# A change to a kernel

A Trainium2 kernel in raw Bass. Each change is traced through the code before it is run; then its result is given, and at the end why.

## The inputs

From the reference program:

~~~python
kernel_name = 'mk_adaln_ffn_d1_seqx_r2_b68b1d'
~~~

The reference program's inputs, by name, type and shape:

~~~text
x: float32 [8, 1024, 512]
cond_1024: float32 [8, 512]
L0_cond_base_layer: float32 [512, 512]
L0_cond_w1: float32 [512, 512]
L0_cond_b1: float32 [512]
L0_cond_w2: float32 [512, 8192]
L0_cond_b2: float32 [8192]
L0_cond_ln_g: float32 [512]
L0_cond_ln_b: float32 [512]
L0_ffn_weight: float32 [512, 512]
L0_ffn_bias: float32 [512]
~~~

## The kernel

This version passes the check below.

~~~python
import concourse.bass as bass
from concourse import mybir
from contextlib import ExitStack
B, T, D = 8, 1024, 512
RANK = 8
P = 128
KC = D // P
N = 512
HALVES = T // N
CHUNK = KC * N
SIDES = 2
SLICES = SIDES * RANK
WHOLE = [2, 5]
SPLIT = [n for n in range(SLICES) if n not in WHOLE]
BR = B * RANK
QUAD = 32
PER_STACK = QUAD // RANK
STACKS = B // PER_STACK
LN_EPS = 1e-5
FP8_MAX = 448.0
HALF_STEP = 8.0
KEEP_MASK = -16
TO_SMALLEST_STEP = 1.5 * 2.0 ** (23 - 9)
def adaln_ffn(nc, x, cond, base, w1, b1, w2, b2, ln_g, ln_b, w, bias, out):
    f32, f32r, bf16, i16 = mybir.dt.float32, mybir.dt.float32r, mybir.dt.bfloat16, mybir.dt.int16
    ALU, ACT, AX = mybir.AluOpType, mybir.ActivationFunctionType, mybir.AxisListType
    LAST = B - 1
    ctx = ExitStack()
    with ctx:
        def sb(name, shape, dt, scope=ctx):
            return scope.enter_context(nc.sbuf_tensor(name, shape, dt))
        def sem(name):
            return ctx.enter_context(nc.semaphore(name))
        y = sb("y", [P, B, KC, T], f32)
        w_q = sb("w_q", [P, KC, D], bf16)
        ident = sb("ident", [P, P], f32)
        ones_row = sb("ones_row", [1, P], f32)
        rank_mask = sb("rank_mask", [P, B], f32)
        b1_col = sb("b1_col", [P, KC], f32)
        g_col = sb("g_col", [P, KC], f32)
        lb_col = sb("lb_col", [P, KC], f32)
        bias_col = sb("bias_col", [P, KC], f32)
        tile_max = sb("tile_max", [P, 2 * B * HALVES], f32)
        part_max = sb("part_max", [P, 1], f32)
        w_part_max = sb("w_part_max", [P, 1], f32)
        w_max = sb("w_max", [P, 1], f32)
        all_max = sb("all_max", [1, 1], f32)
        sc = sb("sc", [P, 10], f32)
        w_scale, w_unscale, y_scale, unscale = (sc[:, n:n + 1] for n in (2, 3, 6, 8))
        w1_sb = y[:, LAST, 0:2, :].rearrange("p a (k n) -> p (a k) n", n=D)
        cond_sb = y[0:B, LAST, 2, 0:D]
        early = ExitStack()
        with early:
            h_spread = sb("h_spread", [P, KC, RANK, P], f32r, early)
            b2_sb = sb("b2_sb", [RANK, SIDES, D], f32, early)
            spread_b2 = sb("spread_b2", [RANK, B, RANK], f32, early)
            spread_rows = sb("spread_rows", [P, STACKS, P // QUAD, QUAD], f32, early)
            ae = sb("ae", [B, D], f32, early)
            bands = sb("bands", [P, P // QUAD, STACKS, PER_STACK], f32, early)
            h_whole = sb("h_whole", [P, KC, len(WHOLE), BR], f32, early)
            ln_stats = sb("ln_stats", [B, nc.vector.BN_STATS_DIM], f32, early)
            ln_mv = sb("ln_mv", [B, nc.vector.BN_AGGR_DIM], f32, early)
            ln_s = sb("ln_s", [B, 3], f32, early)
            ae_t = sb("ae_t", [P, KC, B], f32, early)
            h_t = sb("h_t", [P, KC, B], f32, early)
            h_hi = sb("h_hi", [P, KC, B], f32r, early)
        mid = ExitStack()
        with mid:
            layer_hi = sb("layer_hi", [P, KC, D], f32r, mid)
            layer_lo = sb("layer_lo", [P, KC, D], f32r, mid)
            layer_sum = [sb(f"layer_sum{g}", [P, KC, D // 2], f32, mid) for g in range(2)]
            products = layer_sum[0][:, :, :].rearrange("p (s a) n -> p s (a n)", s=SIDES)
            base_sb = sb("base_sb", [P, KC, D], f32, mid)
            a_stack = sb("a_stack", [P, STACKS, D], f32r, mid)
            b_stack = sb("b_stack", [P, STACKS, D], f32r, mid)
            a_own = sb("a_own", [P, D], f32r, mid)
            part_hi, part_lo = zip(*[[sb(f"part_{which}{n}", [P, KC, N], f32r, mid) for which in ("hi", "lo")]
                                     for n in range(2)])
        late = ExitStack()
        with late:
            scaled = sb("scaled", [P, 2, T], f32, late)
            ffn = [scaled[:, j // 2, T // 2 * (j % 2):T // 2 * (j % 2 + 1)].bitcast(bf16) for j in range(KC)]
            pattern = sb("pattern", [P, 2, 2 * T], i16, late)
            resid_a = sb("resid_a", [P, 3, 2, T], f32, late)
            head = sb("head", [P, N], f32, late)
            resid_b = sb("resid_b", [P, 2, 2, T], f32, late)
            y_q = [sb(f"y_q{n}", [P, KC, T], bf16, late) for n in range(2)]
        ps = ctx.enter_context(nc.psum_tensor("ps", [P, 8, N], f32))
        ps_t, ps_h = ps[:, 0, :], ps[:, 1, :]
        PRODUCT_BANK = 4
        FACTOR_BANK = (6, 2)
        ps_bcast, ps_row = ps[:, 4, 0:1], ps[0:1, 4, P:2 * P]
        cond_in = sem("cond_in")
        small_in = sem("small_in")
        w1_in = sem("w1_in")
        b2_in = sem("b2_in")
        base_in = sem("base_in")
        w_in = sem("w_in")
        w2_in = [sem(f"w2_in{n}") for n in range(4)]
        x_in = [sem(f"x_in{n}") for n in range(2)]
        x0_in = sem("x0_in")
        resid_in = [sem(f"resid_in{n}") for n in range(2)]
        consts = sem("consts")
        spread_steps = sem("spread_steps")
        own = sem("own")
        ln_var = sem("ln_var")
        ln_std = sem("ln_std")
        ae_ready = sem("ae_ready")
        ae_moved = sem("ae_moved")
        ae_t_ready = sem("ae_t_ready")
        h_sum = sem("h_sum")
        h_ready = sem("h_ready")
        spread_ready = sem("spread_ready")
        w2_hi = sem("w2_hi")
        w2_lo = sem("w2_lo")
        w2_used = sem("w2_used")
        product_kept = sem("product_kept")
        factor_mm = sem("factor_mm")
        stack_hi = sem("stack_hi")
        stack_lo = sem("stack_lo")
        spread_zero = sem("spread_zero")
        head_kept = sem("head_kept")
        base_ready = sem("base_ready")
        own_ready = sem("own_ready")
        layer_mm = sem("layer_mm")
        layer_summed = sem("layer_summed")
        layer_hi_ready = sem("layer_hi_ready")
        layer_lo_ready = sem("layer_lo_ready")
        x_hi = sem("x_hi")
        x_lo = sem("x_lo")
        y_mm = sem("y_mm")
        y_kept = sem("y_kept")
        y_maxed = sem("y_maxed")
        wait_carrier = sem("wait_carrier")
        w_part_ready = sem("w_part_ready")
        w_max_ready = sem("w_max_ready")
        w_scale_ready = sem("w_scale_ready")
        w_scaled = sem("w_scaled")
        w_steps = sem("w_steps")
        w_q_ready = sem("w_q_ready")
        max_steps = sem("max_steps")
        part_max_ready = sem("part_max_ready")
        max_row = sem("max_row")
        all_max_ready = sem("all_max_ready")
        max_bcast = sem("max_bcast")
        scale_ready = sem("scale_ready")
        unscale_ready = sem("unscale_ready")
        y_scaled = sem("y_scaled")
        q_rounded = sem("q_rounded")
        q_cut = sem("q_cut")
        q_ready = sem("q_ready")
        ffn_mm = sem("ffn_mm")
        ffn_ready = sem("ffn_ready")
        added = sem("added")
        stored = sem("stored")
        def high_half(ap):
            return ap.bitcast(i16).rearrange("p k (n two) -> p k n two", two=2)[:, :, :, 1]
        def w2_slice(n):
            return y[:, n // 2, 2 * (n % 2):2 * (n % 2) + 2, :].rearrange("p a (k n) -> p (a k) n", n=N)
        def w2_half(n, j):
            return w2_slice(n)[:, 2 * j:2 * j + 2, :]
        w_stage = y[:, LAST, 0:2, :]
        w_pattern = y[:, LAST, 2:3, :].rearrange("p a n -> p (a n)").bitcast(i16).rearrange("p (k n) -> p k n", k=2)
        def resid(t, h):
            if isinstance(t, int) and t == 0:
                return y[:, LAST, 2 * h:2 * h + 2, :]
            if isinstance(t, int) and 2 * t + h < 7:
                half = 2 * t + h - 2
                return resid_a[:, half, :, :] if half < 3 else resid_b[:, half - 3, :, :]
            return y[:, t - 3, 0:2, :] if h else y[:, t - 4, 2:4, :]
        A_DONE = 8
        block = ctx.enter_context(nc.Block())
        @block.sync
        def _(sp):
            sp.dma_start(cond_sb, cond).then_inc(cond_in, 16)
            sp.dma_start(w1_sb, w1).then_inc(w1_in, 16)
            for dst, src in ((g_col[:, :], ln_g), (lb_col[:, :], ln_b),
                             (b1_col[:, :], b1), (bias_col[:, :], bias)):
                sp.dma_start(dst, src).then_inc(small_in, 16)
            sp.dma_start(b2_sb[:, :, :], b2).then_inc(b2_in, 16)
            for n in range(4):
                sp.dma_start(w2_slice(n), w2[n]).then_inc(w2_in[n], 16)
            for n in range(4, SLICES):
                sp.wait_ge(w2_in[n % 4], 16 * (n // 4))
                if n == SLICES - 2:
                    sp.wait_ge(spread_ready, 1)
                sp.dma_start(w2_slice(n), w2[n]).then_inc(w2_in[n % 4], 16)
            sp.wait_ge(w2_used, 4)
            sp.dma_start(y[:, 0, :, 0:N], x[0, :, :, 0:N]).then_inc(x_in[0], 16)
            sp.wait_ge(w2_used, 2 * WHOLE[-1] + 2)
            sp.dma_start(base_sb[:, :, :], base).then_inc(base_in, 16)
            sp.dma_start(y[:, 0, :, N:T], x[0, :, :, N:T]).then_inc(x0_in, 16)
            def load_x(b, par, before):
                sp.wait_ge(w2_used, 4 * b + 4)
                if before is not None:
                    sp.wait_ge(x_in[par], before)
                sp.dma_start(y[:, b, :, :], x[b]).then_inc(x_in[par], 16)
            load_x(1, 1, None)
            sp.wait_ge(w2_used, 2 * SLICES)
            sp.dma_start(w_stage, w).then_inc(w_in, 16)
            for b in range(2, B):
                if b == LAST:
                    sp.wait_ge(w_q_ready, 1)
                load_x(b, b % 2, 16 * (b // 2))
            sp.wait_ge(layer_hi_ready, 2 * B)
            sp.wait_ge(layer_lo_ready, 2 * B)
            def load_resid(t, h):
                sp.dma_start(resid(t, h), x[t - 1, :, 2 * h:2 * h + 2, :]).then_inc(resid_in[t % 2], 16)
            load_resid(1, 0)
            load_resid(1, 1)
            load_resid(2, 0)
            sp.wait_ge(y_mm, 4 * LAST + 2)
            load_resid(2, 1)
            sp.wait_ge(resid_in[1], 32)
            load_resid(3, 0)
            for t in range(B):
                if t + 3 < B:
                    sp.wait_ge(q_rounded, KC * (t + 1) + 2)
                    load_resid(t + 3, 1)
                if t + 4 < B:
                    sp.wait_ge(q_rounded, KC * (t + 1) + 4)
                    sp.wait_ge(resid_in[t % 2], 16 * (t + 2 + t % 2))
                    load_resid(t + 4, 0)
                for h in range(2):
                    if t < B - 1:
                        sp.wait_ge(added, 4 * t + 2 * h + 2)
                        sp.dma_start(out[t - 1 if t else LAST, :, 2 * h:2 * h + 2, :], resid(t, h)).then_inc(stored, 16)
            for j in range(KC):
                sp.wait_ge(added, 4 * LAST + j + 1)
                sp.dma_start(out[LAST - 1, :, j, :], resid(LAST, j // 2)[:, j % 2, :]).then_inc(stored, 16)
            sp.wait_ge(stored, 16 * (2 * (B - 1) + KC))
        @block.gpsimd
        def _(pool):
            pool.memset(ident[:, :], 0.0).then_inc(consts, 1)
            pool.memset(ones_row[:, :], 1.0).then_inc(consts, 1)
            pool.memset(bands[:, :, :, :], 1.0).then_inc(consts, 1)
            pool.memset(spread_b2[:, :, :], 0.0).then_inc(spread_steps, 1)
            pool.memset(spread_rows[:, :, :, :], 0.0).then_inc(spread_steps, 1)
            pool.wait_ge(consts, 3)
            pool.affine_select(out=ident[:, :], in_=ident[:, :], compare_op=ALU.not_equal, fill=1.0, base=0,
                               pattern=[[-1, P]], channel_multiplier=1).then_inc(consts, 1)
            pool.memset(h_spread[:, :, :, :].bitcast(f32), 0.0).then_inc(spread_zero, 1)
            pool.memset(h_whole[:, :, :, :], 0.0).then_inc(spread_zero, 1)
            pool.affine_select(out=bands[:, :, :, :], in_=bands[:, :, :, :], compare_op=ALU.is_ge, fill=0.0,
                               base=0, pattern=[[-QUAD, P // QUAD], [0, STACKS], [-RANK, PER_STACK]],
                               channel_multiplier=1).then_inc(consts, 1)
            pool.wait_ge(consts, 5)
            pool.affine_select(out=bands[:, :, :, :], in_=bands[:, :, :, :], compare_op=ALU.is_ge, fill=0.0,
                               base=RANK - 1, pattern=[[QUAD, P // QUAD], [0, STACKS], [RANK, PER_STACK]],
                               channel_multiplier=-1).then_inc(consts, 1)
            pool.wait_ge(spread_steps, 2)
            pool.affine_select(out=spread_b2[:, :, :], in_=spread_b2[:, :, :], compare_op=ALU.not_equal, fill=1.0,
                               base=0, pattern=[[0, B], [-1, RANK]], channel_multiplier=1)\
                .then_inc(spread_steps, 1)
            for part in range(2):
                pool.wait_ge(spread_steps, 3 + part)
                pool.affine_select(out=spread_rows[:, :, :, :], in_=spread_rows[:, :, :, :],
                                   compare_op=ALU.not_equal, fill=1.0, base=-BR * part,
                                   pattern=[[-QUAD, STACKS], [0, P // QUAD], [-1, QUAD]], channel_multiplier=1)\
                    .then_inc(spread_steps, 1)
            pool.wait_ge(w_part_ready, 1)
            pool.partition_all_reduce(w_max[:, :], w_part_max[:, :], P, bass.bass_isa.ReduceOp.max)\
                .then_inc(w_max_ready, 1)
        @block.scalar
        def _(act):
            act.wait_ge(ln_var, 1)
            act.activation(ln_s[:, 1:2], ln_s[:, 0:1], ACT.Sqrt).then_inc(ln_std, 1)
            def split_w2(i):
                n = SPLIT[i]
                act.wait_ge(w2_in[n % 4], 16 * (n // 4 + 1))
                for j in range(2):
                    if i >= 2:
                        act.wait_ge(w2_used, 2 * SPLIT[i - 2] + j + 1)
                    act.activation(part_hi[i % 2][:, 2 * j:2 * j + 2, :], w2_half(n, j), ACT.Copy).then_inc(w2_hi, 1)
            for i in range(2):
                split_w2(i)
            for m in range(KC):
                act.wait_ge(h_sum, KC)
                act.activation(h_t[:, m, :], ps_h[:, B * m:B * (m + 1)], ACT.Gelu,
                               bias=b1_col[:, m:m + 1]).then_inc(h_ready, 1)
            def keep_product(s):
                act.wait_ge(w2_used, 2 * RANK * (s + 1))
                act.activation(products[:, s, :], ps[:, PRODUCT_BANK + s, :], ACT.Copy).then_inc(product_kept, 1)
            def split_x(b, h, par):
                if isinstance(b, int) and b == 0:
                    act.wait_ge(w2_used, 2 * (SLICES - 1 + h))
                else:
                    act.wait_ge(y_mm, 4 * b + 2 * h - 2)
                if isinstance(b, int) and b == 0 and h == 1:
                    act.wait_ge(x0_in, 16)
                else:
                    act.wait_ge(x_in[par], 16 * ((b + 2 - par) // 2) if isinstance(b, int) else 8 * (b - par) + 16)
                act.activation(part_hi[h][:, :, :], y[:, b, :, N * h:N * (h + 1)], ACT.Copy).then_inc(x_hi, 1)
            def keep_y(b, h, g, first_bank, waited=False):
                if not waited:
                    act.wait_ge(y_mm, 4 * b + 2 * h + g + 1)
                    if not isinstance(b, int):
                        act.sem_inc(wait_carrier, 1)
                bank = first_bank + 2 * g
                act.activation(y[:, b, 2 * g:2 * g + 2, N * h:N * (h + 1)], ps[:, bank:bank + 2, :],
                               ACT.Copy).then_inc(y_kept, 1)
            def split_layer(b, g):
                act.wait_ge(layer_summed, 2 * b + g + 1)
                if not (isinstance(b, int) and b == 0):
                    act.wait_ge(y_mm, 4 * b - 1 + g)
                act.activation(layer_hi[:, :, D // 2 * g:D // 2 * (g + 1)], layer_sum[g][:, :, :],
                               ACT.Copy).then_inc(layer_hi_ready, 1)
            def batch(b, par):
                split_x(b, 1, par)
                keep_y(b, 0, 0, 4 * par)
                split_x(b + 1, 0, 1 - par)
                keep_y(b, 0, 1, 4 * par, waited=True)
                for g in range(2):
                    split_layer(b + 1, g)
                    keep_y(b, 1, g, 4 * par, waited=True)
            for i in range(2, A_DONE):
                split_w2(i)
            keep_product(0)
            split_w2(A_DONE)
            act.wait_ge(factor_mm, STACKS)
            act.activation(a_stack[:, :, :], ps[:, FACTOR_BANK[0]:FACTOR_BANK[0] + STACKS, :], ACT.Copy)\
                .then_inc(stack_hi, 1)
            for i in range(A_DONE + 1, len(SPLIT)):
                split_w2(i)
            split_x(0, 0, 0)
            keep_product(1)
            for s in range(STACKS):
                act.wait_ge(factor_mm, STACKS + s + 1)
                act.activation(b_stack[:, s, :], ps[:, FACTOR_BANK[1] + s, :], ACT.Copy).then_inc(stack_hi, 1)
            for g in range(2):
                split_layer(0, g)
            batch(0, 0)
            act.wait_ge(w_scale_ready, 1)
            act.activation(w_stage, w_stage, ACT.Copy, scale=w_scale).then_inc(w_scaled, 1)
            with act.Fori(0, (B - 2) // 2) as i:
                batch(2 * i + 1, 1)
                batch(2 * i + 2, 0)
            split_x(LAST, 1, 1)
            act.wait_ge(y_maxed, 4 * LAST + 1)
            act.activation(head[:, :], ps[:, 4, :], ACT.Copy).then_inc(head_kept, 1)
            def scale_y(t, h):
                act.activation(y[:, t - 1, 2 * h:2 * h + 2, :], y[:, t - 1, 2 * h:2 * h + 2, :], ACT.Copy,
                               scale=y_scale).then_inc(y_scaled, 1)
            def finish_ffn(t, j):
                act.wait_ge(ffn_mm, (1, 3, 3, 4)[j] if isinstance(t, int) and t == 0 else 4 * t + j + 1)
                if not (isinstance(t, int) and t == 0):
                    act.wait_ge(added, 4 * t + j - 3)
                act.activation(ffn[j], ps[:, 2 * j:2 * j + 2, :].rearrange("p a n -> p (a n)"), ACT.Identity,
                               bias=bias_col[:, j:j + 1], scale=unscale).then_inc(ffn_ready, 1)
            def second(t, last=False):
                if isinstance(t, int) and t == 0:
                    for j in range(KC):
                        finish_ffn(t, j)
                    for h in range(2):
                        scale_y(t + 2, h)
                    return
                for h in range(2):
                    finish_ffn(t, 2 * h)
                    finish_ffn(t, 2 * h + 1)
                    if not last:
                        scale_y(t + 2, h)
            act.wait_ge(scale_ready, 1)
            act.wait_ge(head_kept, 1)
            act.wait_ge(y_kept, 4 * LAST)
            for c in range(KC):
                if c >= 2:
                    act.wait_ge(q_rounded, c - 1)
                act.activation(scaled[:, c % 2, 0:N], head[:, :] if c == 0 else ps[:, 4 + c, :], ACT.Copy,
                               scale=y_scale).then_inc(y_scaled, 1)
                act.activation(scaled[:, c % 2, N:T], ps[:, c, :], ACT.Copy, scale=y_scale).then_inc(y_scaled, 1)
            for h in range(2):
                scale_y(1, h)
            act.wait_ge(unscale_ready, 1)
            second(0)
            with act.Fori(1, B - 2) as t:
                second(t)
            second(B - 2, last=True)
            second(LAST, last=True)
        @block.vector
        def _(dve):
            count = [0]
            def then(instruction):
                count[0] += 1
                instruction.then_inc(own, 1)
                dve.wait_ge(own, count[0])
            dve.wait_ge(cond_in, 16)
            then(dve.bn_stats(out=ln_stats[:, :], in_=cond_sb))
            then(dve.bn_aggr(out=ln_mv[:, :], in_=ln_stats[:, :]))
            dve.tensor_scalar(ln_s[:, 0:1], ln_mv[:, 1:2], LN_EPS, None, ALU.add).then_inc(ln_var, 1)
            dve.wait_ge(ln_std, 1)
            then(dve.reciprocal(ln_s[:, 2:3], ln_s[:, 1:2]))
            dve.tensor_scalar(ae[:, :], cond_sb, ln_mv[:, 0:1], ln_s[:, 2:3], ALU.subtract, ALU.mult)\
                .then_inc(ae_ready, 1)
            dve.wait_ge(small_in, 16 * 4)
            for k in range(KC):
                dve.wait_ge(ae_moved, KC)
                dve.tensor_scalar(ae_t[:, k, :], ps_t[:, B * k:B * (k + 1)], g_col[:, k:k + 1], lb_col[:, k:k + 1],
                                  ALU.mult, ALU.add).then_inc(ae_t_ready, 1)
            def split_w2(i, j):
                dve.wait_ge(w2_hi, 2 * i + j + 1)
                dve.tensor_tensor(part_lo[i % 2][:, 2 * j:2 * j + 2, :], w2_half(SPLIT[i], j),
                                  part_hi[i % 2][:, 2 * j:2 * j + 2, :].bitcast(f32), ALU.subtract).then_inc(w2_lo, 1)
            split_w2(0, 0)
            split_w2(0, 1)
            split_w2(1, 0)
            dve.wait_ge(h_ready, KC)
            then(dve.tensor_copy(h_hi[:, :, :], h_t[:, :, :]))
            dve.wait_ge(spread_zero, 2)
            for r in range(RANK):
                dve.tensor_copy(h_spread[:, :, r, r:BR:RANK], h_hi[:, :, :].bitcast(f32))
                last = dve.tensor_tensor(h_spread[:, :, r, BR + r:P:RANK], h_t[:, :, :], h_hi[:, :, :].bitcast(f32),
                                         ALU.subtract)
            for i, n in enumerate(WHOLE):
                last = dve.tensor_copy(h_whole[:, :, i, n % RANK:BR:RANK], h_t[:, :, :])
            last.then_inc(spread_ready, 1)
            dve.wait_ge(consts, 6)
            dve.tensor_reduce(rank_mask[:, :], bands[:, :, :, :].rearrange("p q s n -> p (s n) q"), AX.X, ALU.add)\
                .then_inc(own, 1)
            count[0] += 1
            def stack_low(stack, s, bank, first, rows):
                at = stack[first:first + rows, s, :]
                return dve.tensor_tensor(at, ps[first:first + rows, bank, :], at.bitcast(f32), ALU.subtract)
            def own_rows(b):
                stack = a_stack[:, b // PER_STACK, :] if isinstance(b, int) else \
                    a_stack[:, bass.ds(b // PER_STACK, 1), :].rearrange("p a n -> p (a n)")
                dve.tensor_scalar(a_own[:, :], stack.bitcast(f32), rank_mask[:, b:b + 1] if isinstance(b, int)
                                  else rank_mask[:, bass.ds(b, 1)], None, ALU.mult).then_inc(own_ready, 1)
            def split_x(b, h):
                dve.wait_ge(x_hi, 2 * b + h + 1)
                dve.tensor_tensor(part_lo[h][:, :, :], y[:, b, :, N * h:N * (h + 1)],
                                  part_hi[h][:, :, :].bitcast(f32), ALU.subtract).then_inc(x_lo, 1)
            def sum_layer(b, first_bank):
                for g in range(2):
                    dve.wait_ge(layer_mm, 2 * b + g + 1)
                    if not (isinstance(b, int) and b == 0):
                        dve.wait_ge(layer_hi_ready, 2 * b + g - 1)
                    bank = first_bank + 2 * g
                    dve.tensor_tensor(layer_sum[g][:, :, :], ps[:, bank:bank + 2, :].rearrange("p a (c n) -> p (a c) n", c=2),
                                      base_sb[:, :, D // 2 * g:D // 2 * (g + 1)],
                                      ALU.add).then_inc(layer_summed, 1)
            def split_layer(b, g):
                dve.wait_ge(layer_hi_ready, 2 * b + g + 1)
                dve.tensor_tensor(layer_lo[:, :, D // 2 * g:D // 2 * (g + 1)], layer_sum[g][:, :, :],
                                  layer_hi[:, :, D // 2 * g:D // 2 * (g + 1)].bitcast(f32), ALU.subtract)\
                    .then_inc(layer_lo_ready, 1)
            def max_y(b, h, g):
                if isinstance(b, int) and b == LAST:
                    dve.wait_ge(y_mm, 4 * b + 2 * h + g + 1)
                    bank = 4 * (1 - h) + 2 * g
                    src = ps[:, bank:bank + 2, :]
                else:
                    dve.wait_ge(y_kept, 4 * b + 2 * h + g + 1)
                    src = y[:, b, 2 * g:2 * g + 2, N * h:N * (h + 1)]
                at = 4 * b + 2 * h + g
                dve.tensor_reduce(tile_max[:, at:at + 1] if isinstance(b, int) else tile_max[:, bass.ds(at, 1)],
                                  src, AX.XY, ALU.max,
                                  apply_absolute_value=True).then_inc(y_maxed, 1)
            step = [0]
            def w_then(instruction):
                step[0] += 1
                instruction.then_inc(w_steps, 1)
                dve.wait_ge(w_steps, step[0])
            def weight_scale():
                dve.wait_ge(w_in, 16)
                dve.tensor_reduce(w_part_max[:, :], w_stage, AX.XY, ALU.max, apply_absolute_value=True)\
                    .then_inc(w_part_ready, 1)
                dve.wait_ge(w_max_ready, 1)
                w_then(dve.tensor_scalar(sc[:, 0:1], w_max[:, :], 1e-12, None, ALU.max))
                w_then(dve.reciprocal(sc[:, 1:2], sc[:, 0:1]))
                dve.tensor_scalar(w_scale, sc[:, 1:2], FP8_MAX, FP8_MAX, ALU.mult, ALU.min).then_inc(w_scale_ready, 1)
                dve.wait_ge(w_scale_ready, 1)
                dve.reciprocal(w_unscale, w_scale).then_inc(w_steps, 1)
                step[0] += 1
            def batch(b, par, last=False):
                if not last:
                    own_rows(b + 1)
                split_x(b, 1)
                if isinstance(b, int) and b == 0:
                    weight_scale()
                for g in range(2):
                    max_y(b, 0, g)
                if not last:
                    sum_layer(b + 1, 4 * (1 - par))
                    split_x(b + 1, 0)
                for g in range(2):
                    if not last:
                        split_layer(b + 1, g)
                    max_y(b, 1, g)
            split_w2(1, 1)
            for i in range(2, A_DONE + 1):
                for j in range(2):
                    split_w2(i, j)
            dve.wait_ge(stack_hi, 1)
            for q in (1, 3):
                last = stack_low(a_stack, slice(0, STACKS), slice(FACTOR_BANK[0], FACTOR_BANK[0] + STACKS), QUAD * q, QUAD)
            then(last)
            own_rows(0)
            for i in range(A_DONE + 1, len(SPLIT)):
                for j in range(2):
                    split_w2(i, j)
            dve.wait_ge(base_in, 16)
            for k in range(KC):
                last = dve.tensor_tensor(base_sb[:, k, P * k:P * (k + 1)], base_sb[:, k, P * k:P * (k + 1)],
                                         ident[:, :], ALU.add)
            last.then_inc(base_ready, 1)
            split_x(0, 0)
            for s in range(STACKS):
                dve.wait_ge(stack_hi, 1 + s + 1)
                stack_low(b_stack, s, FACTOR_BANK[1] + s, 2 * QUAD, 2 * QUAD).then_inc(stack_lo, 1)
            dve.wait_ge(base_ready, 1)
            sum_layer(0, 4)
            for g in range(2):
                split_layer(0, g)
            batch(0, 0)
            dve.wait_ge(w_scaled, 1)
            w_then(dve.tensor_scalar(w_pattern, high_half(w_stage), HALF_STEP, None, ALU.add))
            w_then(dve.tensor_scalar(w_pattern, w_pattern, KEEP_MASK, None, ALU.bitwise_and))
            dve.tensor_scalar(w_q[:, :, :].rearrange("p (a k) n -> p a (k n)", a=2), w_pattern.bitcast(bf16),
                              TO_SMALLEST_STEP, TO_SMALLEST_STEP, ALU.add, ALU.subtract).then_inc(w_q_ready, 1)
            with dve.Fori(0, (B - 2) // 2) as i:
                batch(2 * i + 1, 1)
                batch(2 * i + 2, 0)
            batch(LAST, LAST % 2, last=True)
            dve.wait_ge(y_maxed, 4 * B)
            dve.tensor_reduce(part_max[:, :], tile_max[:, :], AX.X, ALU.max).then_inc(part_max_ready, 1)
            dve.wait_ge(max_row, 1)
            dve.tensor_reduce(all_max[:, :], ps_row, AX.X, ALU.max).then_inc(all_max_ready, 1)
            dve.wait_ge(max_bcast, 1)
            dve.tensor_scalar(sc[:, 4:5], ps_bcast, 1e-12, None, ALU.max).then_inc(max_steps, 1)
            dve.wait_ge(max_steps, 1)
            dve.reciprocal(sc[:, 5:6], sc[:, 4:5]).then_inc(max_steps, 1)
            dve.wait_ge(max_steps, 2)
            dve.tensor_scalar(y_scale, sc[:, 5:6], FP8_MAX, FP8_MAX, ALU.mult, ALU.min).then_inc(scale_ready, 1)
            dve.wait_ge(scale_ready, 1)
            dve.reciprocal(sc[:, 7:8], y_scale).then_inc(max_steps, 1)
            dve.wait_ge(max_steps, 3)
            dve.tensor_scalar(unscale, sc[:, 7:8], w_unscale, None, ALU.mult).then_inc(unscale_ready, 1)
            def round_up(t, h):
                dve.wait_ge(q_ready, KC * t - KC + 2 * h + 2)
                dve.wait_ge(y_scaled, 2 * KC + 2 * (t - 1) + h + 1)
                dve.tensor_scalar(pattern[:, h, :].rearrange("p (k n) -> p k n", k=2),
                                  high_half(y[:, t - 1, 2 * h:2 * h + 2, :]), HALF_STEP, None,
                                  ALU.add).then_inc(q_rounded, 2)
            def cut(t, h):
                dve.wait_ge(q_rounded, KC * t + 2 * h + 2)
                dve.tensor_scalar(pattern[:, h, :], pattern[:, h, :], KEEP_MASK, None, ALU.bitwise_and)\
                    .then_inc(q_cut, 2)
            def small_steps(t, h, par):
                dve.wait_ge(q_cut, KC * t + 2 * h + 2)
                if h == 0 and not (isinstance(t, int) and t < 2):
                    dve.wait_ge(ffn_mm, 4 * t - 4)
                dve.tensor_scalar(y_q[par][:, 2 * h:2 * h + 2, :].rearrange("p k n -> p (k n)"),
                                  pattern[:, h, :].bitcast(bf16), TO_SMALLEST_STEP, TO_SMALLEST_STEP,
                                  ALU.add, ALU.subtract).then_inc(q_ready, 2)
            def add_x(t, j, par):
                if j == 0 and not (isinstance(t, int) and t == 0):
                    dve.wait_ge(resid_in[par], 16 * (t + par))
                dve.wait_ge(ffn_ready, 4 * t + j + 1)
                at = resid(t, j // 2)[:, j % 2, :]
                dve.tensor_tensor(at, at, ffn[j], ALU.add).then_inc(added, 1)
            def second(t, par, last=False):
                if not last:
                    for step_of in (round_up, cut):
                        for h in range(2):
                            step_of(t + 1, h)
                    for h in range(2):
                        small_steps(t + 1, h, 1 - par)
                for j in range(KC):
                    add_x(t, j, par)
            def piece(c):
                return pattern[:, c // 2, T * (c % 2):T * (c % 2 + 1)]
            def round_up_chunk(c):
                dve.wait_ge(y_scaled, 2 * c + 2)
                dve.tensor_scalar(piece(c).rearrange("p (a n) -> p a n", a=1),
                                  high_half(scaled[:, c % 2:c % 2 + 1, :]), HALF_STEP, None, ALU.add)\
                    .then_inc(q_rounded, 1)
            def cut_chunk(c):
                dve.wait_ge(q_rounded, c + 1)
                dve.tensor_scalar(piece(c), piece(c), KEEP_MASK, None, ALU.bitwise_and).then_inc(q_cut, 1)
            def small_steps_chunk(c):
                dve.wait_ge(q_cut, c + 1)
                dve.tensor_scalar(y_q[0][:, c, :], piece(c).bitcast(bf16), TO_SMALLEST_STEP, TO_SMALLEST_STEP,
                                  ALU.add, ALU.subtract).then_inc(q_ready, 1)
            round_up_chunk(0)
            cut_chunk(0)
            for c in range(1, KC):
                round_up_chunk(c)
                small_steps_chunk(c - 1)
                cut_chunk(c)
            small_steps_chunk(KC - 1)
            second(0, 0)
            second(1, 1)
            second(2, 0)
            second(3, 1)
            with dve.Fori(0, (B - 6) // 2) as i:
                second(2 * i + 4, 0)
                second(2 * i + 5, 1)
            second(6, 0)
            second(LAST, LAST % 2, last=True)
        @block.tensor
        def _(pe):
            pe.wait_ge(consts, 6)
            pe.wait_ge(ae_ready, 1)
            for k in range(KC):
                pe.matmul(ps_t[:, B * k:B * (k + 1)], ae[:, P * k:P * (k + 1)], ident[0:B, 0:B],
                          start=True, stop=True).then_inc(ae_moved, 1)
            pe.wait_ge(w1_in, 16)
            pe.wait_ge(ae_t_ready, KC)
            for m in range(KC):
                for k in range(KC):
                    last = pe.matmul(ps_h[:, B * m:B * (m + 1)], y[:, LAST, k // 2, D * (k % 2) + P * m:D * (k % 2) + P * (m + 1)], ae_t[:, k, :],
                                     start=(k == 0), stop=(k == KC - 1))
                last.then_inc(h_sum, 1)
            def finish_factors(side):
                pe.wait_ge(product_kept, side + 1)
                for s in range(STACKS):
                    pe.matmul(ps[:, FACTOR_BANK[side] + s, :], spread_rows[:, s, :, :].rearrange("p a n -> p (a n)"),
                              products[:, side, :], start=True, stop=True).then_inc(factor_mm, 1)
            pe.wait_ge(spread_ready, 1)
            for n in range(SLICES):
                side, r = n // RANK, n % RANK
                if n in WHOLE:
                    pe.wait_ge(w2_in[n % 4], 16 * (n // 4 + 1))
                for j in range(2):
                    if n in WHOLE:
                        for k in range(2 * j, 2 * j + 2):
                            last = pe.matmul(ps[0:BR, PRODUCT_BANK + side, :], h_whole[:, k, WHOLE.index(n), :],
                                             w2_slice(n)[:, k, :], start=False, stop=False)
                    else:
                        i = SPLIT.index(n)
                        pe.wait_ge(w2_lo, 2 * i + j + 1)
                        for k in range(2 * j, 2 * j + 2):
                            for part in (part_hi, part_lo):
                                last = pe.matmul(ps[:, PRODUCT_BANK + side, :], h_spread[:, k, r, :],
                                                 part[i % 2][:, k, :],
                                                 start=(r == 0 and k == 0 and part is part_hi),
                                                 stop=(r == RANK - 1 and k == KC - 1 and part is part_lo))
                    last.then_inc(w2_used, 1)
                if r == 1:
                    pe.wait_ge(b2_in, 16)
                    pe.wait_ge(spread_steps, 5)
                    pe.matmul(ps[0:BR, PRODUCT_BANK + side, :], spread_b2[:, :, :].rearrange("p a n -> p (a n)"),
                              b2_sb[:, side, :], start=False, stop=False)
                if n == SPLIT[A_DONE - 1]:
                    finish_factors(0)
            finish_factors(1)
            def layer(b, first_bank):
                stack = b_stack[:, b // PER_STACK, :] if isinstance(b, int) else \
                    b_stack[:, bass.ds(b // PER_STACK, 1), :].rearrange("p a n -> p (a n)")
                pe.wait_ge(own_ready, b + 1)
                for g in range(2):
                    if not (isinstance(b, int) and b < 2):
                        pe.wait_ge(y_kept, 4 * b - 5 + g)
                    cols = slice(D // 2 * g, D // 2 * (g + 1))
                    for c in range(KC):
                        at = ps[:, first_bank + 2 * g + c // 2, D // 2 * (c % 2):D // 2 * (c % 2 + 1)]
                        last = pe.matmul(at, a_own[:, P * c:P * (c + 1)], stack[:, cols], start=True, stop=True)
                    last.then_inc(layer_mm, 1)
            def x_layer(b, h, first_bank, last_tile=False):
                pe.wait_ge(x_lo, 2 * b + h + 1)
                for g in range(2):
                    if h == 0:
                        pe.wait_ge(layer_lo_ready, 2 * b + g + 1)
                    else:
                        pe.wait_ge(y_kept, 4 * b - 2 + g + 1 if last_tile else 4 * b + g + 1)
                    for m in range(2):
                        c = 2 * g + m
                        for k in range(KC):
                            w_hi = layer_hi[:, k, P * c:P * (c + 1)]
                            w_lo = layer_lo[:, k, P * c:P * (c + 1)]
                            for w_part, x_part in ((w_hi, part_hi), (w_hi, part_lo), (w_lo, part_hi)):
                                last = pe.matmul(ps[:, first_bank + c, :], w_part, x_part[h][:, k, :],
                                                 start=(k == 0 and w_part is w_hi and x_part is part_hi),
                                                 stop=(k == KC - 1 and w_part is w_lo))
                    last.then_inc(y_mm, 1)
            def batch(b, par, last=False):
                x_layer(b, 0, 4 * par)
                if not last:
                    layer(b + 1, 4 * (1 - par))
                x_layer(b, 1, 4 * (1 - par if last else par), last_tile=last)
            pe.wait_ge(stack_lo, 1)
            layer(0, 4)
            pe.wait_ge(stack_lo, STACKS)
            batch(0, 0)
            with pe.Fori(0, (B - 2) // 2) as i:
                batch(2 * i + 1, 1)
                batch(2 * i + 2, 0)
            batch(LAST, LAST % 2, last=True)
            pe.wait_ge(part_max_ready, 1)
            pe.wait_ge(head_kept, 1)
            pe.matmul(ps_row, part_max[:, :], ident[:, :], start=True, stop=True).then_inc(max_row, 1)
            pe.wait_ge(all_max_ready, 1)
            pe.matmul(ps_bcast, ones_row[:, :], all_max[:, :], start=True, stop=True).then_inc(max_bcast, 1)
            def add_chunk(par, j, k):
                for h in range(HALVES):
                    last = pe.matmul(ps[:, 2 * j + h, :], w_q[:, k, P * j:P * (j + 1)],
                                     y_q[par][:, k, N * h:N * (h + 1)], start=(k == 0), stop=(k == KC - 1))
                if k == KC - 1:
                    last.then_inc(ffn_mm, 1)
            def second(t, par):
                pe.wait_ge(q_ready, KC * t + KC)
                for j in range(KC):
                    pe.wait_ge(ffn_ready, 4 * t + j - 3)
                    for k in range(KC):
                        add_chunk(par, j, k)
            pe.wait_ge(w_q_ready, 1)
            pe.wait_ge(y_scaled, 4)
            for k in range(KC):
                pe.wait_ge(q_ready, k + 1)
                for j in (0, 2):
                    add_chunk(0, j, k)
            pe.wait_ge(y_scaled, 2 * KC)
            for j in (1, 3):
                for k in range(KC):
                    add_chunk(0, j, k)
            with pe.Fori(0, (B - 2) // 2) as i:
                second(2 * i + 1, 1)
                second(2 * i + 2, 0)
            second(LAST, LAST % 2)
def kernel(x, cond_1024, L0_cond_base_layer, L0_cond_w1, L0_cond_b1, L0_cond_w2, L0_cond_b2, L0_cond_ln_g,
           L0_cond_ln_b, L0_ffn_weight, L0_ffn_bias):
    import numpy as np
    import concourse.bacc as bacc
    from concourse.bass_utils import run_bass_kernel_spmd
    def rows(a):
        a = np.asarray(a)
        return a.reshape(KC, P, -1).transpose(1, 0, 2)
    def column(a):
        return np.asarray(a).reshape(KC, P).T
    w2 = np.asarray(L0_cond_w2)
    b2 = np.asarray(L0_cond_b2)
    arrays = {
        "x": np.asarray(x).reshape(B, T, KC, P).transpose(0, 3, 2, 1),
        "cond": np.asarray(cond_1024),
        "base": rows(L0_cond_base_layer),
        "w1": rows(L0_cond_w1),
        "b1": column(L0_cond_b1),
        "w2": w2.reshape(KC, P, SIDES, D, RANK).transpose(2, 4, 1, 0, 3).reshape(SLICES, P, KC, D),
        "b2": b2.reshape(SIDES, D, RANK).transpose(2, 0, 1),
        "ln_g": column(L0_cond_ln_g),
        "ln_b": column(L0_cond_ln_b),
        "w": rows(np.asarray(L0_ffn_weight).T),
        "bias": column(L0_ffn_bias),
    }
    arrays = {f"in_{k}": np.ascontiguousarray(v) for k, v in arrays.items()}
    nc = bacc.Bacc("TRN2", target_bir_lowering=False, num_devices=1)
    args = [nc.dram_tensor(k, v.shape, mybir.dt.from_np(v.dtype), kind="ExternalInput").ap()
            for k, v in arrays.items()]
    out = nc.dram_tensor("out", (B, P, KC, T), mybir.dt.float32, kind="ExternalOutput").ap()
    adaln_ffn(nc, *args, out)
    got = run_bass_kernel_spmd(nc, [arrays], core_ids=[0]).results[0]["out"]
    return np.ascontiguousarray(got.transpose(0, 3, 2, 1).reshape(B, T, D))
~~~

## The check

Each version is built for the chip and then run in the instruction-level simulator with its race detector on. The run must end, and the outputs must be finite and agree with the reference within bounds. A version can fail by a data race, a semaphore race, a deadlock, NaN or inf, wrong values, a read of memory that it has not written, or a refusal by the build. The simulator fills memory that was never written with NaN and refuses most reads of bytes that still belong to an earlier tile.

## Change 1, to the kernel above

~~~diff
--- before.py
+++ after.py
@@ -10,7 +10,7 @@
 CHUNK = KC * N
 SIDES = 2
 SLICES = SIDES * RANK
-WHOLE = [2, 5]
+WHOLE = [5, 10]
 SPLIT = [n for n in range(SLICES) if n not in WHOLE]
 BR = B * RANK
 QUAD = 32
@@ -168,7 +168,7 @@
                 half = 2 * t + h - 2
                 return resid_a[:, half, :, :] if half < 3 else resid_b[:, half - 3, :, :]
             return y[:, t - 3, 0:2, :] if h else y[:, t - 4, 2:4, :]
-        A_DONE = 8
+        A_DONE = 10
         block = ctx.enter_context(nc.Block())
         @block.sync
         def _(sp):
~~~

### Trace

1. The diff, hunk by hunk.
- `WHOLE = [5, 10]`: alters `SPLIT`, the fill and reads of `h_whole`, banks 4 and 5, the `part_hi`/`part_lo` rotation, the `w2_used` and `w2_lo` counts, and the SP wait `2 * WHOLE[-1] + 2`.
- `A_DONE = 10`: alters where ACT, DVE and PE place the side 0 factor work, touching `products`, banks 6 and 7, `a_stack` and `factor_mm`.

2. Lists. `SPLIT` is [0,1,2,3,4,6,7,8,9,11,12,13,14,15], still 14 entries. `SPLIT[9]` is 11, so PE calls `finish_factors(0)` after slice 11. `SPLIT.index(n)` is evaluated only when n is not in WHOLE.

3. Is `h_whole` right when the two slices sit on different sides? DVE writes `h_whole[:, :, i, n % RANK:BR:RANK]`: columns 5, 13, ... for i=0 and 2, 10, ... for i=1, over the Pool memset awaited by `spread_zero` 2. PE writes bank `PRODUCT_BANK + side`: bank 4 for n=5, bank 5 for n=10, rows 0:64, `start=False`. Slices 0 and 8 are both split, so each bank is opened by `start=(r == 0 ...)` over all 128 rows and 512 columns first. The written bits are set, and slice 10 accumulates. Its rows 8b+2 are the rank 2 rows of side B. Values hold.

4. Part buffers. ACT at i waits `w2_used >= 2 * SPLIT[i - 2] + j + 1`. For i=2, slice 2 waits for 1 then 2 (slice 0). For i=6, slice 7 waits for 9 and 10 (slice 4). For i=10, slice 12 waits for 19 and 20 (slice 9). For i=13, slice 15 waits for 27 and 28 (slice 13). Each is the last PE use of that parity. DVE follows through `w2_hi`, and PE through `w2_lo`. For x, `split_x(0,0)` waits for 30, which is slice 14, i=12, parity 0; h=1 waits for 32, parity 1. The tail still matches.

5. Does the later factor point deadlock? ACT runs i=2..9; i=9 needs `w2_used` 18, which PE gives after slice 8. `keep_product(0)` needs 16. `split_w2(10)` needs 20, after slice 9. Then ACT waits `factor_mm` 2. DVE runs `range(2, A_DONE + 1)`, through i=10, before `stack_hi`. PE reaches slice 11 with i=9 from both engines, then needs `product_kept` 1, already given. It issues both factor matmuls. ACT copies, DVE passes, and i=11 waits for 23 and 24, already given by slice 11. No cycle.

6. PSUM collisions. `keep_product(0)` reads bank 4 after count 16, while PE works in bank 5; bank 4 is next written by `layer(0, 4)`, much later. Banks 6 and 7 are rewritten by that same call, behind `own_ready` 1, which follows the DVE `stack_low` reads. That closes both.

7. Aliasing of `early` and `mid`. In bytes: `h_spread` 0–16384, `b2_sb` to 20480, `spread_b2` to 20736, `spread_rows` to 21760, `ae` to 23808, `bands` to 23936, `h_whole` to 25984. In `mid`: `layer_hi`/`layer_lo` to 16384, the layer sums to 24576, `base_sb` to 32768. So `base_sb` lies over the end of `h_whole`, which is now read until slice 10. The load sits behind `sp.wait_ge(w2_used, 2 * WHOLE[-1] + 2)`, now 22, exactly slice 10's second increment. The suspected overwrite does not happen.

8. `products` lies over `b2_sb`. Side 0 is written after count 16, and its b2 matmul ran at n=1. Side 1 is written after 32, its b2 matmul at n=9. `layer_sum1` over `spread_rows` is written after `layer_mm`, behind both `finish_factors`.

9. SP held at 22: does anything before it need base or x? Slice loads 4..15 are all issued earlier. PE at n=10 waits `w2_in[2] >= 48`, the loads of slices 2, 6 and 10. Base is first wanted by DVE after i=13, and `x0_in` by `split_x(0,1)`. No cycle.

10. Overwrites of w2 by x: `load_x(1)` waits 8, covering slices 2 and 3; slice 2 is now read by ACT and DVE, both before PE's use. `load_x(2)` waits 12 for slice 5; `load_x(5)` waits 24 for slice 10. Each `w2_in` increment waits for the previous one, so the thresholds stay unambiguous.

11. Weighing: no fault found. The riskiest access is the base load over `h_whole`, closed by the wait at 22; next is the moved factor point, closed by step 5. The forecast is a pass.

Verdict before the run: it passes the check (chance of passing: 95 in 100).

### Result

The version passed the check.

## Why change 1 passed

A near version failed with a data race:

~~~text
RaceCondition: Single-core race (core 0)
WRITE(part_hi0) without proper synchronization with prior op READ(part_hi0) which is DVE instruction #60, but this WRITE is only synchronized with DVE instructions through #59.
Prior Instruction I-688 : DVE TensorTensor wait:S[w2_hi]>=29 out=[dt.float32r@part_lo0_set:[[2048, 128], [1, 1024]]] in=[dt.float32@y_set+30720:[[32768, 128], [1, 1024]], dt.float32@part_hi0_set:[[2048, 128], [1, 1024]]] op=AluOpType.subtract  update:S[w2_lo]++1
[cut]
~~~

From that version to this one:

~~~diff
--- before.py
+++ after.py
@@ -11,5 +11,5 @@
 SIDES = 2
 SLICES = SIDES * RANK
-WHOLE = [5]
+WHOLE = [5, 10]
 SPLIT = [n for n in range(SLICES) if n not in WHOLE]
 BR = B * RANK
~~~

The easiest place to break was the hand-over of `part_hi[0]` from the last w2 slices to x. `split_x(0, 0, 0)` does not look at `SPLIT`: it waits on `act.wait_ge(w2_used, 2 * (SLICES - 1 + h))`, which is 30, the end of slice 14. That is enough only if slice 15 does not use buffer 0.

With `WHOLE = [5, 10]`, `SPLIT` has 14 entries. Slice 14 is i=12 in buffer 0, and slice 15 is i=13 in buffer 1. Count 30 frees buffer 0, and count 32 (h=1) frees buffer 1.

The near version's `WHOLE = [5]` leaves 15 entries. Slice 14 is then i=13 in buffer 1, and slice 15 is i=14 in buffer 0. The message names that use: `wait:S[w2_hi]>=29` is 2*14+0+1, and `y_set+30720` is slice 15's offset (7*4096+2*1024). The unsynchronized WRITE to `part_hi0` is likely the ACT copy in `split_x(0, 0, 0)`, which the message does not print. The line that differs, `WHOLE`, restores the parity.

The rule, from the code and the message, is that a buffer may be rewritten by another engine only after a wait that covers its last reader. The second risk, `base_sb` over the end of `h_whole`, is held by `sp.wait_ge(w2_used, 2 * WHOLE[-1] + 2)`, now 22.

On a chip. No chip run of this version is shown, and a pass in the simulator leaves that open.

The trace in hindsight. Step 4 decided it: it found `split_x(0,0)` waiting for 30, slice 14, i=12, parity 0, and slice 15 on parity 1. The near run confirms that this is where the design breaks. The last step ranked the base load and the factor point as riskiest instead, although its reasons for both hold on a recount. The pass settles for the checker the aliasing in steps 7 and 8, the order in step 5 and the accumulation across both banks in step 3.

To carry over. When a change alters how many items rotate through two buffers, recompute which buffer the last item uses and check that the next user's fixed wait threshold covers that buffer's last reader.
